# A change to a kernel

A Trainium2 kernel in Tile for eight cores. Each change is traced through the code before it is run; then its result is given, and at the end why.

## The inputs

From the reference program:

~~~python
kernel_name = 'mk_conv_seq_d2_conv_nchw128_r2_e094ff'
~~~

The reference program's inputs, by name, type and shape, before any split over the cores:

~~~text
x: bfloat16 [32, 64, 56, 56]
L0_conv_w1: bfloat16 [64, 64, 3, 3]
L0_conv_gamma1: bfloat16 [64]
L0_conv_beta1: bfloat16 [64]
L0_conv_w2: bfloat16 [64, 64, 3, 3]
L0_conv_gamma2: bfloat16 [64]
L0_conv_beta2: bfloat16 [64]
L1_conv_a: bfloat16 [64]
L1_conv_b: bfloat16 [64]
L1_conv_alpha_table: bfloat16 [32, 8]
L1_conv_mix: bfloat16 [64, 8]
L1_conv_id_gain: bfloat16 [64]
L1_conv_bias: bfloat16 [64]
~~~

## The kernel

This version passes the check below.

~~~python
import math
import numpy as np
import concourse.bass as bass
from concourse import mybir
from concourse.act_funcs import IDENTITY_SAT240 as SAT
from concourse.kernels.custom_comms.operand import DstId, remote_transfer
from concourse.libnrt import (
    TRN2_NUM_CORES_PER_NODE,
    PhysicalAddress,
    get_dma_mask_from_physical,
    logical_to_physical_core_id,
)
F32 = mybir.dt.float32
F16 = mybir.dt.float16
BF16 = mybir.dt.bfloat16
ACT = mybir.ActivationFunctionType
ALU = mybir.AluOpType
PSUM = bass.MemoryType.PSUM
AX = mybir.AxisListType
NCORES = 8
NI = 4
H = 56
HW = H * H
SL = 29
WP = 57
GROUPS = [list(range(NCORES))]
NQ = 4
UC = 784
MAGIC = 1.5 * 2.0**23
ENGS = 8
def input_shard_spec():
    return {"x": (("core_a", "core_b", "hbm"), None, None, None)}
def _mask(rank, ps, pd):
    free = get_dma_mask_from_physical(ps, pd)
    prefer = [e for e in range(16) if free >> e & 1]
    if rank < 4:
        prefer.sort(key=lambda e: (e // 4) % 2)
    assert len(prefer) >= ENGS
    return sum(1 << e for e in prefer[:ENGS])
def _constants():
    k = np.arange(128)
    parts = {}
    parts["I"] = (k[:, None] % 64 == np.arange(64)[None]).astype(np.float16)
    parts["f1"] = (k[:, None] % 64 == k[None] % 64) / 16.0
    parts["f2"] = (k[:, None] % 16 == k[None] % 16) / 64.0
    img, par, c = k // 32, k // 16 % 2, k % 16
    m = np.arange(64)
    parts["mp"] = np.concatenate(
        [
            (img[:, None] == m[None] // 16) & (c[:, None] == m[None] % 16) & (par[:, None] == p)
            for p in range(2)
        ],
        axis=1,
    )
    s1 = (k[:, None] == k[None] % 64) * 1.0
    sq = np.concatenate([(k[:, None] == 16 * q + k[None] % 16) * 1.0 for q in range(NQ)], axis=1)
    parts["sel"] = np.concatenate([s1, sq], axis=1)
    return {n: v.astype(np.float16) for n, v in parts.items()}
def kernel(tc, ins, outs):
    nc = tc.nc
    x = ins["x"]
    out = outs[0]
    V = nc.vector
    cms = []
    def enter(cm):
        cms.append(cm)
        return cm.__enter__()
    pp = enter(tc.sbuf_pool(name="persist", bufs=1))
    hh = pp.tile([128, NI * 28 * WP + 3], F16, name="hh")
    c2 = pp.tile([128, NQ, 28, H], F16, name="c2")
    xq = pp.tile([128, NQ, 28 * H], BF16, name="xq")
    W1 = pp.tile([128, 6, NQ, 2, 16], F16, name="W1")
    We = pp.tile([128, 6, NQ, 2, 16], F16, name="We")
    pa_cm = tc.sbuf_pool(name="pa", bufs=1)
    pa = pa_cm.__enter__()
    stage = [pa.tile([128, 57, H], BF16, name=f"stage{n}") for n in range(NI)]
    xp = pa.tile([128, NI * SL * WP + 3], BF16, name="xp")
    wn = pa.tile([64, 2, 576], BF16, name="wn")
    ws = pa.tile([64, 2, 3, 5, 64], BF16, name="ws")
    W0 = pa.tile([128, 6, 128], BF16, name="W0")
    c1 = pa.tile([128, NI, 28, H], F32, name="c1")
    cst_np = _constants()
    order = ("I", "f1", "f2", "mp", "sel")
    offs, tot = {}, 0
    for nm in order:
        offs[nm] = tot
        tot += cst_np[nm].shape[1]
    cd = nc.inline_tensor(np.concatenate([cst_np[nm] for nm in order], axis=1), name="cons")
    cs = pp.tile([128, tot], F16, name="cs")
    I64h = pp.tile([128, 64], F16, name="I64h")
    def cget(nm, lo, hi):
        return cs[:, offs[nm] + lo : offs[nm] + hi]
    nc.sync.dma_start(out=wn[:, 0, :], in_=ins["L0_conv_w1"].rearrange("o i a b -> o (i a b)"))
    nc.scalar.dma_start(out=I64h[:], in_=cd[:, 0:64])
    for n in range(NI):
        for r in range(2):
            o = 1 - r
            cuts = ((0, 20), (20, 56)) if n == 0 else ((0, 56),)
            for lo, hi in cuts:
                (nc.sync if r == 0 else nc.scalar).dma_start(
                    out=stage[n][64 * r : 64 * r + 64, lo + o : hi + o, :],
                    in_=x[n, :, lo:hi, :],
                )
        if n == 0:
            nc.sync.dma_start(out=cs[:], in_=cd[:])
            nc.scalar.dma_start(
                out=wn[:, 1, :], in_=ins["L0_conv_w2"].rearrange("o i a b -> o (i a b)")
            )
    names = (
        "L0_conv_gamma1",
        "L0_conv_beta1",
        "L0_conv_gamma2",
        "L0_conv_beta2",
        "L1_conv_a",
        "L1_conv_b",
        "L1_conv_id_gain",
        "L1_conv_bias",
    )
    prm = pp.tile([64, 8], BF16, name="prm")
    mix = pp.tile([64, 8], BF16, name="mix")
    al = pp.tile([32, 8], BF16, name="al")
    for i, nm in enumerate(names):
        nc.sync.dma_start(out=prm[:, i : i + 1], in_=ins[nm].rearrange("(p o) -> p o", o=1))
    nc.sync.dma_start(out=mix[:], in_=ins["L1_conv_mix"][:, :])
    nc.sync.dma_start(out=al[:], in_=ins["L1_conv_alpha_table"][:, :])
    for q in range(NQ):
        for h in range(2):
            for n in range(NI):
                nc.sync.dma_start(
                    out=xq[64 * h + 16 * n : 64 * h + 16 * n + 16, q, :],
                    in_=x[n, 16 * q : 16 * q + 16, 28 * h : 28 * h + 28, :].rearrange(
                        "c a b -> c (a b)"
                    ),
                )
    xps = xp[:, : NI * SL * WP].rearrange("p (n s w) -> p n s w", n=NI, s=SL)
    hps = hh[:, : NI * 28 * WP].rearrange("p (n s w) -> p n s w", n=NI, s=28)
    V.memset(ws[:, 0], 0.0)
    V.memset(xps[:, :, :, 0:1], 0.0)
    V.memset(xp[:, NI * SL * WP :], 0.0)
    for n in range(NI):
        nc.gpsimd.memset(stage[n][0:64, 0, :], 0.0)
        nc.gpsimd.memset(stage[n][64:128, 56, :], 0.0)
    nc.gpsimd.memset(ws[:, 1], 0.0)
    nc.gpsimd.memset(hps[:, :, :, 0:1], 0.0)
    nc.gpsimd.memset(hh[:, NI * 28 * WP :], 0.0)
    nc.gpsimd.memset(We[:], 0.0)
    kb = pp.tile([128, 2], F32, name="kb")
    nc.gpsimd.memset(kb[:, 0:1], -23.0 / 48.0)
    nc.gpsimd.memset(kb[:, 1:2], 23.0 / 48.0)
    I64b = pp.tile([128, 64], BF16, name="I64b")
    V.tensor_copy(I64b[:], I64h[:])
    psw_cm = tc.tile_pool(name="psw", bufs=1, space=PSUM)
    psw = psw_cm.__enter__()
    def sign(i):
        nc.scalar.activation(
            ws[:, i, :, 1:4, :],
            wn[:, i, :].rearrange("p (c a b) -> p b a c", a=3, b=3),
            ACT.Sign,
        )
    def weights(i):
        pw = psw.tile([128, 2, 512], F32, name="pw")
        for kt in range(2):
            for kx in range(3):
                for p in range(2):
                    base = 2 * kt + 1 - p
                    nc.tensor.matmul(
                        pw[:, kt, (kx * 2 + p) * 64 : (kx * 2 + p) * 64 + 64],
                        ws[:, i, kx, base : base + 2, :].rearrange("p a c -> p (a c)"),
                        I64b[0:64, :],
                        start=True,
                        stop=True,
                    )
        return pw
    sign(0)
    pw = weights(0)
    V.tensor_copy(W0[:, 0:3, :], pw[:, 0, 0:384].rearrange("k (x m) -> k x m", x=3))
    nc.scalar.copy(W0[:, 3:6, :], pw[:, 1, 0:384].rearrange("k (x m) -> k x m", x=3))
    for n in range(NI):
        for lo, hi in ((0, 10), (10, 29)) if n == 0 else ((0, 29),):
            V.tensor_copy(
                xps[:, n, lo:hi, 1:57],
                stage[n][:, 2 * lo : 2 * hi - 1 : 2, :],
            )
    def win(t, slot, dx, ns):
        o = slot * WP + dx
        return t[:, o : o + ns * WP].rearrange("p (s w) -> p s w", w=WP)[:, :, 0:H]
    psc_cm = tc.tile_pool(name="psc", bufs=3, space=PSUM)
    psc = psc_cm.__enter__()
    stats1 = pp.tile([128, 16, 6], F32, name="stats1")
    def conv1(n):
        for t in range(4):
            ps = psc.tile([128, 512], F32, name="psconv")
            pv = ps[:, 0:392].rearrange("p (s w) -> p s w", w=H)
            for kt in range(2):
                for kx in range(3):
                    nc.tensor.matmul(
                        pv,
                        W0[:, kt * 3 + kx, :],
                        win(xp, n * SL + 7 * t + kt, kx, 7),
                        start=(kt == 0 and kx == 0),
                        stop=(kt == 1 and kx == 2),
                    )
            V.bn_stats(stats1[:, n * 4 + t, :], ps[:, 0:392])
            nc.scalar.copy(c1[:, n, 7 * t : 7 * t + 7, :], pv)
    conv1(0)
    conv1(1)
    sign(1)
    pw = weights(1)
    for kt in range(2):
        src = pw[:, kt, 0:384].rearrange("k (x p q c) -> k x q p c", x=3, p=2, q=NQ)
        for p in range(2):
            nc.scalar.copy(W1[:, 3 * kt : 3 * kt + 3, :, p, :], src[:, :, :, p, :])
        nc.gpsimd.tensor_copy(
            We[:, 3 * kt : 3 * kt + 3, :, kt, :], W1[:, 3 * kt : 3 * kt + 3, :, kt, :]
        )
    fold = pp.tile([128, 256], F32, name="fold")
    nc.gpsimd.tensor_copy(fold[:], cget("f1", 0, 256))
    sel = pp.tile([64, 640], BF16, name="sel")
    nc.gpsimd.tensor_copy(sel[:], cs[0:64, offs["sel"] : offs["sel"] + 640])
    pm = psw.tile([128, 512], F32, name="pm")
    nc.tensor.matmul(pm[0:8, :], mix[:], sel[:, 128:640], start=True, stop=True)
    mixT = pp.tile([8, 512], BF16, name="mixT")
    nc.scalar.copy(mixT[:], pm[0:8, :])
    pq = psw.tile([128, 256], F32, name="pq")
    nc.tensor.matmul(pq[0:8, 0:32], al[:], I64b[0:32, 0:32], start=True, stop=True)
    alT = pp.tile([8, 32], BF16, name="alT")
    nc.scalar.copy(alT[:], pq[0:8, 0:32])
    for j in range(NQ + 1):
        nc.tensor.matmul(
            pq[:, 32 + 8 * j : 40 + 8 * j], sel[:, 128 * j : 128 * j + 128], prm[:],
            start=True, stop=True,
        )
    for q in range(NQ):
        nc.tensor.matmul(
            pq[:, 128 + 32 * q : 160 + 32 * q], mixT[:, 128 * q : 128 * q + 128], alT[:],
            start=True, stop=True,
        )
    prmf = pp.tile([128, NQ + 1, 8], F32, name="prmf")
    nc.scalar.copy(prmf[:].rearrange("p a b -> p (a b)"), pq[:, 32:72])
    beta = pp.tile([128, NQ, 32], F32, name="beta")
    nc.scalar.copy(beta[:].rearrange("p a b -> p (a b)"), pq[:, 128:256])
    conv1(2)
    conv1(3)
    qs = [((k // 3) - 5, (k // 3) - 5, (k // 3) - 4)[k % 3] for k in range(31)]
    lo_d = nc.inline_tensor(
        np.tile(np.array([q - 0.5 for q in qs], np.float32), (128, NQ)), name="lows"
    )
    lows = pp.tile([128, NQ, 31], F32, name="lows_sb")
    nc.sync.dma_start(out=lows[:].rearrange("p a b -> p (a b)"), in_=lo_d[:])
    G = nc.gpsimd
    db = pp.tile([128, NQ, 31], F16, name="db")
    G.tensor_tensor(db[:], beta[:, :, 1:32], beta[:, :, 0:31], ALU.subtract)
    D = pp.tile([128, NQ, 32, 64], F16, name="D")
    for q in range(NQ):
        G.tensor_tensor(
            D[:, q, 0:31, :],
            I64h[:].unsqueeze(1).to_broadcast([128, 31, 64]),
            db[:, q, :].unsqueeze(2).to_broadcast([128, 31, 64]),
            ALU.mult,
        )
        G.tensor_scalar(D[:, q, 31, :], I64h[:], prmf[:, q + 1, 6:7], None, ALU.mult)
    IS = pp.tile([128, 6, 64], F16, name="IS")
    for i, f in enumerate((1.0, 2.0, -1.0, -2.0, 0.25, -0.25)):
        G.tensor_scalar(IS[:, i, :], I64h[:], f, None, ALU.mult)
    dl = pp.tile([128, NQ, 31], F32, name="dl")
    cst = pp.tile([128, NQ], F32, name="cst")
    AC = pp.tile([128, NQ, 2], F32, name="AC")
    pss_cm = tc.tile_pool(name="pss", bufs=1, space=PSUM)
    pss = pss_cm.__enter__()
    def bn_send(mvs, li):
        nq = len(mvs)
        send = pp.tile([128, nq, 2], F32, name=f"send{li}")
        recv = pp.tile([128, NCORES, nq * 2], F32, name=f"recv{li}")
        for i, mv in enumerate(mvs):
            V.tensor_copy(send[:, i, 0:1], mv[:, 0:1])
            V.scalar_tensor_tensor(
                send[:, i, 1:2], mv[:, 0:1], mv[:, 0:1], mv[:, 1:2], ALU.mult, ALU.add
            )
        with tc.collective(replica_groups=GROUPS, shared_outs=[recv[:]], sems=1) as cc:
            (sem,) = cc.sems
            cc.remote_dma_broadcast_einops(
                recv[:], send[:].rearrange("p a b -> p (a b)"), remote_sem=sem,
                repeat="R p f -> S p R f",
            )
            cc.wait_inc(sem, 16, acquire=[recv[:]])
        return recv
    def bn_fold(recv, nq, fi, gb, li, pt):
        tot = pp.tile([128, nq * 2], F32, name=f"tot{li}")
        st = pp.tile([128, 6, nq], F32, name=f"st{li}")
        V.tensor_reduce(
            out=tot[:], in_=recv[:].rearrange("p r f -> p f r"), op=ALU.add, axis=AX.X
        )
        nc.tensor.matmul(
            pt[:, 0 : 2 * nq], fold[:, 128 * fi : 128 * fi + 128], tot[:], start=True, stop=True
        )
        mean = pp.tile([128, 2 * nq], F32, name=f"mean{li}")
        V.tensor_copy(mean[:], pt[:, 0 : 2 * nq])
        mn = mean[:].rearrange("p (a b) -> p b a", b=2)
        V.tensor_mul(st[:, 0, :], mn[:, 0], mn[:, 0])
        V.tensor_sub(st[:, 1, :], mn[:, 1], st[:, 0, :])
        V.tensor_scalar(st[:, 1, :], st[:, 1, :], 0.0, 1e-5, ALU.max, ALU.add)
        nc.scalar.activation(st[:, 2, :], st[:, 1, :], ACT.Sqrt)
        V.reciprocal(st[:, 3, :], st[:, 2, :])
        V.tensor_mul(st[:, 4, :], st[:, 3, :], gb[0])
        V.tensor_mul(st[:, 0, :], mn[:, 0], st[:, 4, :])
        V.tensor_sub(st[:, 5, :], gb[1], st[:, 0, :])
        return st
    mv1 = pp.tile([128, 2], F32, name="mv1")
    V.bn_aggr(mv1[:], stats1[:].rearrange("p a b -> p (a b)"))
    recv1 = bn_send([mv1], 0)
    V.tensor_mul(dl[:], db[:], lows[:])
    for q in range(NQ):
        V.tensor_reduce(out=cst[:, q : q + 1], in_=dl[:, q, :], op=ALU.add, axis=AX.X)
    V.tensor_sub(cst[:], beta[:, :, 0], cst[:])
    V.tensor_add(cst[:], cst[:], prmf[:, 1:, 7])
    V.tensor_scalar(AC[:], prmf[:, 1:, 4:6], 15.5 / 3.0, None, ALU.mult)
    st1 = bn_fold(recv1, 1, 0, (prmf[:, 0, 0:1], prmf[:, 0, 1:2]), 0, pss.tile([128, 8], F32, name="pt"))
    s1, b1 = st1[:, 4, :], st1[:, 5, :]
    tmpf = pa.tile([128, 2, 10, H], F16, name="tmpf")
    for lo, hi in ((0, 10), (10, 19), (19, 28)):
        for n in (0, 1):
            nc.scalar.activation(
                hps[:, n, lo:hi, 1:57], c1[:, n, lo:hi, :], ACT.Relu, bias=b1, scale=s1
            )
        for n in (2, 3):
            V.tensor_scalar(
                tmpf[:, n - 2, 0 : hi - lo, :], c1[:, n, lo:hi, :], s1, b1, ALU.mult, ALU.add
            )
            V.tensor_scalar(
                hps[:, n, lo:hi, 1:57], tmpf[:, n - 2, 0 : hi - lo, :], 0.0, None, ALU.max
            )
    pss_cm.__exit__(None, None, None)
    psc_cm.__exit__(None, None, None)
    psw_cm.__exit__(None, None, None)
    pa_cm.__exit__(None, None, None)
    pb = enter(tc.sbuf_pool(name="pb", bufs=1))
    psy = enter(tc.tile_pool(name="psy", bufs=1, space=PSUM))
    pse = enter(tc.tile_pool(name="pse", bufs=2, space=PSUM))
    psc_cm = tc.tile_pool(name="psc2", bufs=1, space=PSUM)
    psc = psc_cm.__enter__()
    stats2 = pp.tile([128, NQ, 4, 6], F32, name="stats2")
    mv2 = pp.tile([128, NQ, 2], F32, name="mv2")
    Ds2 = pp.tile([128, NQ, 2, 64], F16, name="Ds2")
    bnst = {}
    def conv2(q):
        for t in range(3):
            ps = psc.tile([128, 512], F32, name="psA" if t % 2 == 0 else "psB")
            pv = ps[:, 0:504].rearrange("p (s w) -> p s w", w=H)
            for kt in range(2):
                for kx in range(3):
                    for n in range(NI):
                        nc.tensor.matmul(
                            pv[32 * n : 32 * n + 32],
                            W1[:, kt * 3 + kx, q].rearrange("k p c -> k (p c)"),
                            win(hh, n * 28 + 9 * t + kt, kx, 9),
                            start=(kt == 0 and kx == 0),
                            stop=(kt == 1 and kx == 2),
                        )
            V.bn_stats(stats2[:, q, t, :], ps[:, 0:504])
            nc.scalar.copy(c2[:, q, 9 * t : 9 * t + 9, :], pv)
            yield
        ps = psc.tile([128, 512], F32, name="psB")
        pv = ps[:, 0:H].rearrange("p (s w) -> p s w", w=H)
        for p in range(2):
            for kx in range(3):
                for n in range(NI):
                    nc.tensor.matmul(
                        pv[32 * n : 32 * n + 32],
                        We[:, p * 3 + kx, q].rearrange("k p c -> k (p c)"),
                        win(hh, n * 28 + (27 if p == 0 else 0), kx, 1),
                        start=(p == 0 and kx == 0),
                        stop=(p == 1 and kx == 2),
                    )
        V.bn_stats(stats2[:, q, 3, :], ps[:, 0:H])
        nc.scalar.copy(c2[:, q, 27:28, :], pv)
        V.bn_aggr(mv2[:, q, :], stats2[:, q].rearrange("p a b -> p (a b)"))
        yield
    def scale2(qlist, recv, li):
        nq = len(qlist)
        q0 = qlist[0]
        st = bn_fold(
            recv, nq, 1, (prmf[:, 1 + q0 : 1 + q0 + nq, 2], prmf[:, 1 + q0 : 1 + q0 + nq, 3]), li,
            pse.tile([128, 2, 512], F32, name="e")[:, 0, 0:8],
        )
        for i, q in enumerate(qlist):
            V.tensor_scalar(
                Ds2[:, q].rearrange("p a b -> p (a b)"), cget("mp", 0, 128),
                st[:, 4, i : i + 1], None, ALU.mult,
            )
            bnst[q] = st[:, 5, i : i + 1]
    def tmp():
        return pb.tile([128, UC], F16, name="tmp", bufs=12)
    state = {}
    def chain(u):
        q, t2 = u // 2, u % 2
        vps = pse.tile([128, 2, 512], F32, name="e")
        for b in range(2):
            for h in range(2):
                o = (14 * t2 + 7 * b) * H
                nc.tensor.matmul(
                    vps[64 * h : 64 * h + 64, b, 0:392],
                    I64b[64 * h : 64 * h + 64, :],
                    xq[64 * h : 64 * h + 64, q, o : o + 392],
                    start=True,
                    stop=False,
                )
            todo = {}
            for h in range(2):
                todo[h] = []
                r0 = 28 * h + 14 * t2 + 7 * b
                vv = vps[64 * h : 64 * h + 64, b, 0:392].rearrange("p (s w) -> p s w", w=H)
                for par in range(2):
                    rows = [r for r in range(r0, r0 + 7) if r % 2 == 1 - par]
                    if rows[0] == 0:
                        todo[h].append((vv[:, 0:1, :], par, 27, 1))
                        rows = rows[1:]
                    s = (rows[0] - 1) // 2 if par == 0 else rows[0] // 2 - 1
                    k0 = rows[0] - r0
                    todo[h].append((vv[:, k0 : k0 + 2 * len(rows) - 1 : 2, :], par, s, len(rows)))
            for i in range(max(len(v) for v in todo.values())):
                for h in range(2):
                    if i < len(todo[h]):
                        o_, par, s, ns = todo[h][i]
                        nc.tensor.matmul(
                            o_, Ds2[:, q, par, :], c2[:, q, s : s + ns, :],
                            start=False, stop=(i == len(todo[h]) - 1),
                        )
        xo = pb.tile([128, UC], F16, name="xo", bufs=3)
        nc.scalar.activation(
            xo[:].rearrange("p (b f) -> p b f", b=2), vps[:, :, 0:392], ACT.Relu, bias=bnst[q]
        )
        w = tmp()
        nc.scalar.activation(
            w[:], xo[:], SAT, bias=AC[:, q, 1:2], scale=AC[:, q, 0:1]
        )
        yield
        r, z, cl, d = tmp(), tmp(), tmp(), tmp()
        V.tensor_scalar(r[:], w[:], MAGIC, MAGIC, ALU.add, ALU.subtract)
        V.tensor_tensor(z[:], w[:], r[:], ALU.subtract)
        Z2 = tmp()
        nc.scalar.activation(Z2[:], z[:], ACT.Square, scale=3.0)
        V.tensor_scalar(cl[:], z[:], -1.0 / 6.0, 1.0 / 6.0, ALU.max, ALU.min)
        V.tensor_tensor(d[:], z[:], cl[:], ALU.subtract)
        D2 = tmp()
        nc.scalar.activation(D2[:], d[:], ACT.Square, scale=math.sqrt(6.75))
        yield
        Q, ZQ = tmp(), tmp()
        V.tensor_scalar(Q[:], Z2[:], -0.5, 0.625, ALU.mult, ALU.add)
        V.tensor_tensor(ZQ[:], z[:], Q[:], ALU.mult)
        yield
        D3, Dp = tmp(), tmp()
        V.tensor_tensor(D3[:], D2[:], d[:], ALU.mult)
        V.tensor_scalar(Dp[:], D3[:], 0.0, None, ALU.max)
        yield
        E = pb.tile([128, 3, UC], F16, name="E", bufs=2)
        sums = (
            (0, ((w, 0), (ZQ, 2), (Z2, 4), (Dp, 3))),
            (1, ((w, 0), (ZQ, 1), (D3, 1))),
            (2, ((w, 0), (ZQ, 2), (Z2, 5), (D3, 3), (Dp, 1))),
        )
        for m, terms in sums:
            eps = pse.tile([128, 2, 512], F32, name="e")
            for i, (t, wi) in enumerate(terms):
                for b in range(2):
                    for h in range(2):
                        nc.tensor.matmul(
                            eps[64 * h : 64 * h + 64, b, 0:392],
                            IS[64 * h : 64 * h + 64, wi, :],
                            t[64 * h : 64 * h + 64, 392 * b : 392 * b + 392],
                            start=(i == 0),
                            stop=(i == len(terms) - 1),
                        )
            kw = {} if m == 1 else {"bias": kb[:, 0:1] if m == 0 else kb[:, 1:2]}
            nc.scalar.activation(
                E[:, m, :].rearrange("p (b f) -> p b f", b=2), eps[:, :, 0:392],
                ACT.Identity, **kw,
            )
            yield
        state[u] = (xo, E)
    def clips(u):
        q = u // 2
        xo, E = state.pop(u)
        yps = psy.tile([128, 2, 512], F32, name="y")
        def accum(k, feat, start, stop):
            for rr in range(2):
                for cc_ in range(2):
                    nc.tensor.matmul(
                        yps[64 * cc_ : 64 * cc_ + 64, rr, 0:392],
                        D[64 * rr : 64 * rr + 64, q, k, :],
                        feat[64 * rr : 64 * rr + 64, 392 * cc_ : 392 * cc_ + 392],
                        start=start,
                        stop=stop,
                    )
        accum(31, xo[:], True, False)
        for win_ in range(11):
            lo, hi = (0, 2) if win_ == 0 else (1, 3) if win_ == 10 else (0, 3)
            f = pb.tile([128, 3, UC], F16, name="feat", bufs=4)
            qv = float(win_ - 5)
            V.tensor_scalar(
                f[:, lo:hi, :], E[:, lo:hi, :], qv - 0.5, qv + 0.5, ALU.max, ALU.min
            )
            for m in range(lo, hi):
                k = (3 * win_ + 1, 3 * win_, 3 * (win_ - 1) + 2)[m]
                accum(k, f[:, m, :], False, win_ == 10 and m == hi - 1)
            yield
        O = pb.tile([128, 2, 392], BF16, name="O", bufs=3)
        nc.scalar.activation(O[:], yps[:, :, 0:392], ACT.Identity, bias=cst[:, q : q + 1])
        state[u] = O
        yield
    ov = out.rearrange("(R n) (q c) h w -> q R n c (h w)", R=NCORES, q=NQ)
    def gather(u):
        O = state.pop(u)
        q, t2 = u // 2, u % 2
        recv = pb.tile([128, NCORES, 2, 392], BF16, name="recv", bufs=4)
        with tc.collective(replica_groups=GROUPS, shared_outs=[recv[:]], sems=2) as cc:
            sem, passed = cc.sems
            told = cc.remote_sem_update_broadcast(passed).ins
            for arm in tc.SwitchCoreId(
                [mybir.EngineType.Pool, mybir.EngineType.SP], n=4 * TRN2_NUM_CORES_PER_NODE
            ):
                rank = arm.logical % NCORES
                pd = logical_to_physical_core_id(
                    arm.logical - rank, arm.node_id_4, trn_type="TRN2"
                )
                pa_ = PhysicalAddress.from_phys(pd)
                cc.remote_dma_fused(
                    [
                        remote_transfer(
                            dst_ids=[DstId(rid=pa_.rid, pnc=pa_.pnc)],
                            dma_engine_mask=_mask(rank, arm.pa.phys, pd),
                            remote_sem=sem.sem,
                            src=O[:].rearrange("p r f -> p (r f)"),
                            dst=recv[:, rank].rearrange("p r f -> p (r f)"),
                        )
                    ]
                )
                if rank == 0:
                    cc.wait_inc(sem, ENGS * NCORES, acquire=[recv[:]])
                    for R in range(NCORES):
                        for cp in range(2):
                            o0 = (14 * t2 + 7 * cp) * H
                            nc.sync.dma_start(
                                out=ov[q, R].rearrange("n c (h f) -> n c h f", h=2)[
                                    :, :, :, o0 : o0 + 392
                                ].rearrange("n c h f -> n c h f"),
                                in_=recv[64 * cp : 64 * cp + 64, R],
                            )
            cc.wait_inc(passed, told.remote_sem_inc(), acquire=[recv[:]])
    def run(*gens):
        gens = list(gens)
        while gens:
            for g in list(gens):
                if next(g, StopIteration) is StopIteration:
                    gens.remove(g)
    run(conv2(0))
    recv_a = bn_send([mv2[:, 0]], 1)
    run(conv2(1))
    run(conv2(2))
    scale2([0], recv_a, 1)
    run(conv2(3), chain(0))
    recv_b = bn_send([mv2[:, 1], mv2[:, 2], mv2[:, 3]], 2)
    psc_cm.__exit__(None, None, None)
    psy2 = enter(tc.tile_pool(name="psy2", bufs=1, space=PSUM))
    ypools = [psy, psy2]
    NU = 2 * NQ
    for u in range(NU):
        psy = ypools[u % 2]
        g = [clips(u)]
        if u + 1 < NU:
            if u == 1:
                scale2([1, 2, 3], recv_b, 2)
            g.append(chain(u + 1))
        run(*g)
        gather(u)
    for cm in reversed(cms):
        cm.__exit__(None, None, None)
~~~

## The check

Each version is built for the chip and then run in the instruction-level simulator with its race detector on. The run must end, and the outputs must be finite and agree with the reference within bounds. A version can fail by a data race, a semaphore race, a deadlock, NaN or inf, wrong values, a read of memory that it has not written, or a refusal by the build. The simulator fills memory that was never written with NaN and refuses most reads of bytes that still belong to an earlier tile. Tile gives a tile its slot at its first write; tiles of one tag take their slots in the order in which the code first writes them, while other ready work may be reordered; a deadlock over slots is found when the kernel is built. The race detector takes semaphore waits and drains, with what follows from them, as order. Queue order serves between TensorE's matmuls and transposes, except in the row-tile case below; on another engine it does not order a compute instruction's write after an earlier compute instruction's read, whatever the distance. It also counts as data races, when nothing orders them, two engines on one PSUM bank and 32-partition quadrant, reads included; two matmuls from different row tiles of one tiling mode into one bank and quadrant; and two Pool instructions in which different Q7 cores both read or both write the same 16 partitions, the cores being counted from each operand's start partition. A wait on an engine's compute instruction covers its earlier compute instructions. Most reads of SBUF or PSUM bytes last written under another tensor's name are refused, padding included.

## Change 1, to the kernel above

~~~diff
--- before.py
+++ after.py
@@ -333,6 +333,10 @@
     psc_cm.__exit__(None, None, None)
     psw_cm.__exit__(None, None, None)
     pa_cm.__exit__(None, None, None)
+    ms = tc.manual_schedule(
+        engines={mybir.EngineType.PE, mybir.EngineType.Activation, mybir.EngineType.DVE}
+    )
+    ms.__enter__()
     pb = enter(tc.sbuf_pool(name="pb", bufs=1))
     psy = enter(tc.tile_pool(name="psy", bufs=1, space=PSUM))
     pse = enter(tc.tile_pool(name="pse", bufs=2, space=PSUM))
@@ -388,10 +392,12 @@
                 st[:, 4, i : i + 1], None, ALU.mult,
             )
             bnst[q] = st[:, 5, i : i + 1]
-    def tmp():
-        return pb.tile([128, UC], F16, name="tmp", bufs=12)
-    state = {}
-    def chain(u):
+    def tile16(name, bufs):
+        return pb.tile([128, UC], F16, name=name, bufs=bufs)
+    def sub(t, b):
+        return t[:, 392 * b : 392 * b + 392]
+    st_ = {}
+    def p_v(u):
         q, t2 = u // 2, u % 2
         vps = pse.tile([128, 2, 512], F32, name="e")
         for b in range(2):
@@ -425,91 +431,116 @@
                             o_, Ds2[:, q, par, :], c2[:, q, s : s + ns, :],
                             start=False, stop=(i == len(todo[h]) - 1),
                         )
-        xo = pb.tile([128, UC], F16, name="xo", bufs=3)
+        xo = tile16("xo", 4)
         nc.scalar.activation(
             xo[:].rearrange("p (b f) -> p b f", b=2), vps[:, :, 0:392], ACT.Relu, bias=bnst[q]
         )
-        w = tmp()
+        w = tile16("w", 3)
+        nc.scalar.activation(w[:], xo[:], SAT, bias=AC[:, q, 1:2], scale=AC[:, q, 0:1])
+        st_[u] = {"xo": xo, "w": w}
+    def p_r(u):
+        s = st_[u]
+        s["r"] = tile16("r", 2)
+        V.tensor_scalar(s["r"][:], s["w"][:], MAGIC, MAGIC, ALU.add, ALU.subtract)
+    def p_z(u):
+        s = st_[u]
+        s["z"] = tile16("z", 2)
+        V.tensor_tensor(s["z"][:], s["w"][:], s["r"][:], ALU.subtract)
+        s["Z2"] = tile16("Z2", 2)
+        nc.scalar.activation(s["Z2"][:], s["z"][:], ACT.Square, scale=3.0)
+    def p_cl(u):
+        s = st_[u]
+        s["cl"] = tile16("cl", 1)
+        V.tensor_scalar(s["cl"][:], s["z"][:], -1.0 / 6.0, 1.0 / 6.0, ALU.max, ALU.min)
+    def p_d(u):
+        s = st_[u]
+        s["d"] = tile16("d", 2)
+        V.tensor_tensor(s["d"][:], s["z"][:], s["cl"][:], ALU.subtract)
+        s["D2"] = tile16("D2", 2)
+        nc.scalar.activation(s["D2"][:], s["d"][:], ACT.Square, scale=math.sqrt(6.75))
+    def p_q(u):
+        s = st_[u]
+        s["Q"] = tile16("Q", 1)
+        V.tensor_scalar(s["Q"][:], s["Z2"][:], -0.5, 0.625, ALU.mult, ALU.add)
+    def p_zq(u):
+        s = st_[u]
+        s["ZQ"] = tile16("ZQ", 2)
+        V.tensor_tensor(s["ZQ"][:], s["z"][:], s["Q"][:], ALU.mult)
+    def p_d3(u):
+        s = st_[u]
+        s["D3"] = tile16("D3", 2)
+        V.tensor_tensor(s["D3"][:], s["D2"][:], s["d"][:], ALU.mult)
+    def p_dp(u):
+        s = st_[u]
+        s["Dp"] = tile16("Dp", 2)
+        V.tensor_scalar(s["Dp"][:], s["D3"][:], 0.0, None, ALU.max)
+    SUMS = (
+        (("w", 0), ("ZQ", 2), ("Z2", 4), ("Dp", 3)),
+        (("w", 0), ("ZQ", 1), ("D3", 1)),
+        (("w", 0), ("ZQ", 2), ("Z2", 5), ("D3", 3), ("Dp", 1)),
+    )
+    def p_e(u, m):
+        s = st_[u]
+        if m == 0:
+            s["E"] = pb.tile([128, 3, UC], F16, name="E", bufs=2)
+        eps = pse.tile([128, 2, 512], F32, name="e")
+        for i, (t, wi) in enumerate(SUMS[m]):
+            for h in range(2):
+                for b in range(2):
+                    nc.tensor.matmul(
+                        eps[64 * b : 64 * b + 64, h, 0:392],
+                        IS[64 * h : 64 * h + 64, wi, :],
+                        sub(s[t], b)[64 * h : 64 * h + 64],
+                        start=(i == 0),
+                        stop=(i == len(SUMS[m]) - 1),
+                    )
+        kw = {} if m == 1 else {"bias": kb[:, 0:1] if m == 0 else kb[:, 1:2]}
         nc.scalar.activation(
-            w[:], xo[:], SAT, bias=AC[:, q, 1:2], scale=AC[:, q, 0:1]
-        )
-        yield
-        r, z, cl, d = tmp(), tmp(), tmp(), tmp()
-        V.tensor_scalar(r[:], w[:], MAGIC, MAGIC, ALU.add, ALU.subtract)
-        V.tensor_tensor(z[:], w[:], r[:], ALU.subtract)
-        Z2 = tmp()
-        nc.scalar.activation(Z2[:], z[:], ACT.Square, scale=3.0)
-        V.tensor_scalar(cl[:], z[:], -1.0 / 6.0, 1.0 / 6.0, ALU.max, ALU.min)
-        V.tensor_tensor(d[:], z[:], cl[:], ALU.subtract)
-        D2 = tmp()
-        nc.scalar.activation(D2[:], d[:], ACT.Square, scale=math.sqrt(6.75))
-        yield
-        Q, ZQ = tmp(), tmp()
-        V.tensor_scalar(Q[:], Z2[:], -0.5, 0.625, ALU.mult, ALU.add)
-        V.tensor_tensor(ZQ[:], z[:], Q[:], ALU.mult)
-        yield
-        D3, Dp = tmp(), tmp()
-        V.tensor_tensor(D3[:], D2[:], d[:], ALU.mult)
-        V.tensor_scalar(Dp[:], D3[:], 0.0, None, ALU.max)
-        yield
-        E = pb.tile([128, 3, UC], F16, name="E", bufs=2)
-        sums = (
-            (0, ((w, 0), (ZQ, 2), (Z2, 4), (Dp, 3))),
-            (1, ((w, 0), (ZQ, 1), (D3, 1))),
-            (2, ((w, 0), (ZQ, 2), (Z2, 5), (D3, 3), (Dp, 1))),
-        )
-        for m, terms in sums:
-            eps = pse.tile([128, 2, 512], F32, name="e")
-            for i, (t, wi) in enumerate(terms):
-                for b in range(2):
-                    for h in range(2):
-                        nc.tensor.matmul(
-                            eps[64 * h : 64 * h + 64, b, 0:392],
-                            IS[64 * h : 64 * h + 64, wi, :],
-                            t[64 * h : 64 * h + 64, 392 * b : 392 * b + 392],
-                            start=(i == 0),
-                            stop=(i == len(terms) - 1),
-                        )
-            kw = {} if m == 1 else {"bias": kb[:, 0:1] if m == 0 else kb[:, 1:2]}
-            nc.scalar.activation(
-                E[:, m, :].rearrange("p (b f) -> p b f", b=2), eps[:, :, 0:392],
-                ACT.Identity, **kw,
-            )
-            yield
-        state[u] = (xo, E)
-    def clips(u):
+            s["E"][:, m, :].rearrange("p (b f) -> p b f", b=2), eps[:, :, 0:392],
+            ACT.Identity, **kw,
+        )
+    def p_clip(u, win_):
         q = u // 2
-        xo, E = state.pop(u)
-        yps = psy.tile([128, 2, 512], F32, name="y")
-        def accum(k, feat, start, stop):
-            for rr in range(2):
-                for cc_ in range(2):
+        s = st_[u]
+        if win_ == 0:
+            s["y"] = ypool[0].tile([128, 2, 512], F32, name="y")
+            for b in range(2):
+                for h in range(2):
                     nc.tensor.matmul(
-                        yps[64 * cc_ : 64 * cc_ + 64, rr, 0:392],
-                        D[64 * rr : 64 * rr + 64, q, k, :],
-                        feat[64 * rr : 64 * rr + 64, 392 * cc_ : 392 * cc_ + 392],
-                        start=start,
-                        stop=stop,
+                        s["y"][64 * h : 64 * h + 64, b, 0:392],
+                        D[64 * h : 64 * h + 64, q, 31, :],
+                        sub(s["xo"], b)[64 * h : 64 * h + 64],
+                        start=True,
+                        stop=False,
                     )
-        accum(31, xo[:], True, False)
-        for win_ in range(11):
-            lo, hi = (0, 2) if win_ == 0 else (1, 3) if win_ == 10 else (0, 3)
-            f = pb.tile([128, 3, UC], F16, name="feat", bufs=4)
-            qv = float(win_ - 5)
-            V.tensor_scalar(
-                f[:, lo:hi, :], E[:, lo:hi, :], qv - 0.5, qv + 0.5, ALU.max, ALU.min
-            )
-            for m in range(lo, hi):
-                k = (3 * win_ + 1, 3 * win_, 3 * (win_ - 1) + 2)[m]
-                accum(k, f[:, m, :], False, win_ == 10 and m == hi - 1)
-            yield
+        lo, hi = (0, 2) if win_ == 0 else (1, 3) if win_ == 10 else (0, 3)
+        f = pb.tile([128, 3, UC], F16, name="feat", bufs=4)
+        qv = float(win_ - 5)
+        V.tensor_scalar(
+            f[:, lo:hi, :], s["E"][:, lo:hi, :], qv - 0.5, qv + 0.5, ALU.max, ALU.min
+        )
+        for m in range(lo, hi):
+            k = (3 * win_ + 1, 3 * win_, 3 * (win_ - 1) + 2)[m]
+            last = win_ == 10 and m == hi - 1
+            for b in range(2):
+                for h in range(2):
+                    nc.tensor.matmul(
+                        s["y"][64 * h : 64 * h + 64, b, 0:392],
+                        D[64 * b : 64 * b + 64, q, k, :],
+                        f[64 * b : 64 * b + 64, m, 392 * h : 392 * h + 392],
+                        start=False,
+                        stop=last,
+                    )
+    def p_o(u):
+        s = st_[u]
         O = pb.tile([128, 2, 392], BF16, name="O", bufs=3)
-        nc.scalar.activation(O[:], yps[:, :, 0:392], ACT.Identity, bias=cst[:, q : q + 1])
-        state[u] = O
-        yield
+        nc.scalar.activation(
+            O[:], s["y"][:, :, 0:392], ACT.Identity, bias=cst[:, u // 2 : u // 2 + 1]
+        )
+        s["O"] = O
     ov = out.rearrange("(R n) (q c) h w -> q R n c (h w)", R=NCORES, q=NQ)
     def gather(u):
-        O = state.pop(u)
+        O = st_.pop(u)["O"]
         q, t2 = u // 2, u % 2
         recv = pb.tile([128, NCORES, 2, 392], BF16, name="recv", bufs=4)
         with tc.collective(replica_groups=GROUPS, shared_outs=[recv[:]], sems=2) as cc:
@@ -536,41 +567,67 @@
                 )
                 if rank == 0:
                     cc.wait_inc(sem, ENGS * NCORES, acquire=[recv[:]])
-                    for R in range(NCORES):
-                        for cp in range(2):
-                            o0 = (14 * t2 + 7 * cp) * H
+                    for h in range(2):
+                        o0 = (28 * h + 14 * t2) * H
+                        for n in range(NI):
+                            p0 = 64 * h + 16 * n
                             nc.sync.dma_start(
-                                out=ov[q, R].rearrange("n c (h f) -> n c h f", h=2)[
-                                    :, :, :, o0 : o0 + 392
-                                ].rearrange("n c h f -> n c h f"),
-                                in_=recv[64 * cp : 64 * cp + 64, R],
+                                out=ov[q, :, n, :, o0 : o0 + UC].rearrange("R c f -> c R f"),
+                                in_=recv[p0 : p0 + 16].rearrange("p R b f -> p R (b f)"),
                             )
             cc.wait_inc(passed, told.remote_sem_inc(), acquire=[recv[:]])
-    def run(*gens):
-        gens = list(gens)
-        while gens:
-            for g in list(gens):
-                if next(g, StopIteration) is StopIteration:
-                    gens.remove(g)
-    run(conv2(0))
+    NU = 2 * NQ
+    ypool = [psy]
+    PLAN = {
+        0: [(p_cl, 1)],
+        1: [(p_d, 1), (p_q, 1)],
+        2: [(p_zq, 1), (p_v, 2)],
+        3: [(p_d3, 1)],
+        4: [(p_dp, 1)],
+        5: [(lambda u: p_e(u, 0), 1)],
+        6: [(lambda u: p_e(u, 1), 1)],
+        7: [(lambda u: p_e(u, 2), 1)],
+        8: [(p_r, 2)],
+        9: [(p_z, 2)],
+    }
+    for _ in conv2(0):
+        pass
     recv_a = bn_send([mv2[:, 0]], 1)
-    run(conv2(1))
-    run(conv2(2))
+    for _ in conv2(1):
+        pass
+    for _ in conv2(2):
+        pass
     scale2([0], recv_a, 1)
-    run(conv2(3), chain(0))
+    c = conv2(3)
+    for f in (p_v, p_r, p_z):
+        f(0)
+    next(c)
+    for f in (p_cl, p_d, p_q):
+        f(0)
+    next(c)
+    for f in (p_zq, p_d3, p_dp, p_v):
+        f(0 if f is not p_v else 1)
+    next(c)
+    p_e(0, 0)
+    next(c)
     recv_b = bn_send([mv2[:, 1], mv2[:, 2], mv2[:, 3]], 2)
+    p_e(0, 1)
+    p_e(0, 2)
+    p_r(1)
+    p_z(1)
     psc_cm.__exit__(None, None, None)
     psy2 = enter(tc.tile_pool(name="psy2", bufs=1, space=PSUM))
-    ypools = [psy, psy2]
-    NU = 2 * NQ
     for u in range(NU):
-        psy = ypools[u % 2]
-        g = [clips(u)]
-        if u + 1 < NU:
-            if u == 1:
+        ypool[0] = (psy, psy2)[u % 2]
+        for i in range(11):
+            p_clip(u, i)
+            if u == 0 and i == 1:
                 scale2([1, 2, 3], recv_b, 2)
-            g.append(chain(u + 1))
-        run(*g)
+            for f, k in PLAN.get(i, ()):
+                if u + k < NU:
+                    f(u + k)
+        p_o(u)
         gather(u)
+    ms.__exit__(None, None, None)
     for cm in reversed(cms):
         cm.__exit__(None, None, None)
~~~

### Trace

1. Hunks, in order.
 - A `tc.manual_schedule` over PE, Activation and DVE opens before `pb`, and closes before the pools do.
 - `tmp()` (one tag, 12 slots) becomes per-name tags `w` 3, `r`, `z`, `Z2`, `d`, `D2`, `ZQ`, `D3`, `Dp` 2 each, `cl` and `Q` 1 each; `xo` goes from 3 slots to 4. `chain` is split into `p_v` … `p_e`.
 - `p_e` writes `eps[64*b:…, h]` instead of `eps[64*h:…, b]`, in the two banks of an `e` slot.
 - `clips` becomes `p_clip`/`p_o`. The skip term writes `y[64*h:…, b]` from `D[64*h:…]` and `xo`. The feature terms write `y[64*h:…, b]` from `D[64*b:…]` and `f[64*b:…]`.
 - `gather` stores 8 DMAs of `[16, 8, 784]` instead of 16. Its collective and semaphores stay.
 - `run` is replaced by a straight order with `PLAN`.

2. Could the fixed order deadlock over slots? PSUM `e` has two slots. Each `p_v` and `p_e` is followed at once by its ACT reader, and `scale2` reads its tile with `V.tensor_copy(mean…)` right after the matmul. So each slot's reader precedes the slot's next writer in code order.
 - Prelude: `p_v(0)`, `p_v(1)`, `p_e(0,0)`, `p_e(0,1)`, `p_e(0,2)`. No writer needs a reader that comes later.
 - Middle trip, u=3: window 0 `p_cl(4)`, window 1 `p_d(4)`, `p_q(4)`, window 2 `p_zq(4)`, `p_v(5)`, windows 5–7 `p_e(4,·)`, windows 8–9 `p_r(5)`, `p_z(5)`. `w(5)` takes the third slot at most: `w(3)` had its last read in `p_e(3,2)`, during u=2. `Z2(5)` at window 9 takes the slot of `Z2(3)`, last read in `p_e(3,2)`.
 - `E(4)` at window 5 takes the slot of `E(2)`, last read at window 10 of u=2. `E(3)` holds the other.
 - `cl(4)` is read at window 1, before `cl(5)`. `Q` likewise at window 2. `xo(u+2)` at window 2 leaves `xo(u+1)`, `xo(u+2)` live, within 4.
 - Last trip, u=7: `u + k < NU` drops every entry.
 No cycle appears.

3. Is every value made before its use? `scale2([1, 2, 3], …)` runs at u=0, window 1, and `p_v(2)` (q=1) comes at window 2. `p_v(1)` is q=0, covered by `scale2([0], …)`. `p_r(1)` and `p_z(1)` run before `p_cl(1)`. `conv2(3)` yields four times and four `next(c)` calls reach its `bn_aggr`, before `bn_send(… 2)`. Closed.

4. Space: growth in `pb` is 25 tiles of 1568 bytes against 15, so 15,680 bytes. `pb` is then 39,200 + `E` 9,408 + `feat` 18,816 + `O` 4,704 + `recv` 50,176 = 122,304 bytes. The large persistent tiles (`hh` 12,774, `c2` and `xq` 12,544 each, `D` 16,384, and roughly 12 KiB of smaller ones) bring it to about 189,000, against about 212,992 usable. It fits. PSUM is 2 + 4 + 2 banks, and `psy2` takes the two banks that `psc2` gave up.

5. Do the layouts still agree? `xo` holds partition 64h + 16n + c, free (b, f). In `p_e`, `IS[64 * h…]` with `sub(s[t], b)[64 * h…]` lands in `eps[64*b…, h]`, so `E` holds partition 64b + j, free (h, f). `p_clip` reads `f[64 * b…, m, 392 * h…]`, block b and half h, and writes `y[64*h…, b]`. The skip term writes half h, block b to the same place. `D` repeats over the two partition halves (`I64h` is modulo 64, `prmf` and `beta` modulo 16). The sums agree.
 The output takes `recv[p0 : p0 + 16]` with p0 = 64h + 16n to row offset 28h + 14·t2, with (b f) being 784 contiguous values. That is the right place.

6. Row tiles in `p_e`: the operand start 64h is the row tile, and the bank is h. Row tile 0 writes only bank 0 and row tile 1 only bank 1, for each column half. No bank and quadrant gets two row tiles. The previous tile in the slot was read by ACT or DVE, and the new first write waits on that release. Closed.

7. Row tiles in `p_v`: `I64b[64 * h…]` writes partitions 64h of bank b, so a given quadrant sees one 64-row tile. The later `Ds2` matmuls use all 128 rows, another tiling mode. These lines are unchanged.

8. Row tiles in `y`: does one quadrant of one bank get both? The skip term:
 `s["y"][64 * h : 64 * h + 64, b, 0:392]` with `D[64 * h : 64 * h + 64, q, 31, :]`.
 - b=0, h=0: row tile 0, bank 0, quadrants 0–1.
 - b=0, h=1: row tile 1 (start 64), bank 0, quadrants 2–3.
 - b=1, h=0: row tile 0, bank 1, quadrants 0–1.
 - b=1, h=1: row tile 1, bank 1, quadrants 2–3.
 The feature terms: `D[64 * b : 64 * b + 64, q, k, :]` into the same slice.
 - b=0, h=1: row tile 0, bank 0, quadrants 2–3.
 - b=1, h=0: row tile 1, bank 1, quadrants 0–1.
 So bank 0, quadrants 2–3, is first written by row tile 1 and then by row tile 0. Bank 1, quadrants 0–1, is the mirror case. Both are 64×64 matmuls, one tiling mode. The old `accum` used `D[64 * rr…]` into bank `rr` for `xo` as well as for features, so each bank had one row tile.

9. Does some wait order the skip matmuls before window 0's feature matmuls? The feature matmuls wait for DVE's `f`. For u=0 that `tensor_scalar` needs `E(0)` from ACT, whose matmuls come earlier on PE than the skip matmuls. For u=3 its `feat` slot release covers matmuls of u=2, also earlier. Nothing on DVE or ACT reads `y` until `p_o(u)` after window 10. No PE instruction lies between the two groups, so no wait can carry the completion of the skip matmuls back to PE. For `y(u)` itself, the slot wait is on `p_o(u-2)`, again earlier.

10. Would queue order suffice? The Trainium skill's PSUM page says that different row tiles cannot access one PSUM bank at the same time and that software must synchronise them, and that two TensorE writes from different row tiles of one tiling mode into one bank × quadrant raise a collision. The check excludes row tiles from TensorE queue order. The automatic same-tensor dependence between two TensorE instructions is queue order only. The manual schedule fixes issue order and adds no semaphore visible in the printed lines. The pair stays unordered, in every unit from u=0.

11. The rest of `gather`: `passed` and `sem` are waited on as before, and the eight stores read `recv` after `cc.wait_inc(sem, ENGS * NCORES, …)`, with `passed` holding back reuse as before. `O` has three slots, `recv` four, unchanged. Nothing new.

12. Forecast: slots, space, layouts and the output stores appear sound, and the numbers would agree if the matmuls stayed in order. The fault in steps 8–10 holds on every schedule: the skip term of `y` at (b=0, h=1) from row tile 1, and the window 0 feature matmul from row tile 0, meet in bank 0, quadrants 2–3, with no wait between. The race detector should report it as a PSUM conflict at the first unit.

Verdict before the run: it fails with a data race (chance of passing: 6 in 100).

### Result

The version failed with a data race.

~~~text
concourse.bass_interp.WorkerRaceCondition: Worker process crashed during simulation: 1 (exit code 1), 2 (exit code 1), 3 (exit code 1), 4 (exit code 1), 5 (exit code 1), 6 (exit code 1), 7 (exit code 1), 8 (exit code 1)
Worker 1 raised bass_rust.PsumBankConflict: PSUM bank conflict (core 0): PE WRITE(y_1104) and the earlier PE WRITE(y_1104) both use PSUM bank 0, partitions 64-95, and nothing orders them: the earlier instruction is PE instruction #1182 and engine PE is only synchronized with PE instructions through #1138. PSUM collision: two Tensor Engine matmuls from different row tiles (stationary operands at SBUF partitions 64 and 0, tiling mode 64x64) write the same PSUM bank quadrant (partitions 64-127 and 64-127) without ordering. The PE array runs different row tiles of one tiling mode concurrently; on  [cut]
Prior Instruction I-1106 :  PE Matmult out=[dt.float32@y_1104_set+65536:[[1024, 64], [1, 392]]] in=[dt.float16@xo_877_set+50176:[[784, 64], [1, 392]], dt.float16@D_416_set+526272:[[8192, 64], [1, 64]]] start_tensor_calc=True stop_tensor_calc=False tile_size=(64, 64) tile_position=(64, 64) ldweights=False  layer=timed_kernel
Current Instruction I-1112 :  PE Matmult out=[dt.float32@y_1104_set+65536:[[1024, 64], [1, 392]]] in=[dt.float16@feat_1109_set+392:[[2352, 64], [1, 392]], dt.float16@D_416_set+64:[[8192, 64], [1, 64]]] start_tensor_calc=False stop_tensor_calc=False tile_size=(64, 64) tile_position=(0, 64) ldweights=False  layer=timed_kernel
Prior Instruction Traceback:
File "kernel.py", line 623, in kernel
p_clip(u, i)
File "kernel.py", line 509, in p_clip
nc.tensor.matmul(
~~~

## Trying a fix

Steps 8 to 10 found it: I-1106 is the skip matmul (`xo`, row tile 64) and I-1112 a window 0 feature matmul (row tile 0), both into `y_1104` bank 0, upper quadrants. One row tile per quadrant is needed; untransposing `E` gives it and keeps the `y` layout that `gather` stores.

~~~diff
--- before.py
+++ after.py
@@ -489,5 +489,5 @@
                 for b in range(2):
                     nc.tensor.matmul(
-                        eps[64 * b : 64 * b + 64, h, 0:392],
+                        eps[64 * h : 64 * h + 64, b, 0:392],
                         IS[64 * h : 64 * h + 64, wi, :],
                         sub(s[t], b)[64 * h : 64 * h + 64],
@@ -527,6 +527,6 @@
                     nc.tensor.matmul(
                         s["y"][64 * h : 64 * h + 64, b, 0:392],
-                        D[64 * b : 64 * b + 64, q, k, :],
-                        f[64 * b : 64 * b + 64, m, 392 * h : 392 * h + 392],
+                        D[64 * h : 64 * h + 64, q, k, :],
+                        f[64 * h : 64 * h + 64, m, 392 * b : 392 * b + 392],
                         start=False,
                         stop=last,
~~~

`E` now holds partition half h and free block b, like `xo`. Skip and feature terms both write `y[64*h…, b]` from row tile h, so each bank quadrant sees one row tile, as `p_v` already does. Both sums and the eight stores keep their places, and slots and space are untouched. The risk left is a later fault in the manual schedule or the stores, which the stop at the first unit hid. Chance of passing: 87 in 100.

The patched version passed the check.

The pass confirms that slots and stores were sound behind the first fault; the patched version was not run on a chip. The patch cures the fault and adds no wait. It gives up the transposed `E` of `p_e`, while the eight contiguous stores stay. "One row tile per quadrant is needed" is too strong: a wait between the two groups would also serve. No other printed place needs mending.

## Why change 1 failed

The deciding rule is the check's own: queue order serves between TensorE instructions, except between matmuls of different row tiles of one tiling mode into one bank and quadrant. Before the change both terms of `accum` took the row tile from `rr`, which also picked the bank.

Such writes can go wrong on a chip too: the Trainium skill's PSUM page reports them measured on trn2, with error 1004 at four or more fp32 columns per matmul.

The trace in hindsight. The forecast was right. Step 8 decided it by listing row tile, bank and quadrants for both terms; steps 9 and 10 showed that neither a wait nor queue order helps.

Recounted: 25 tiles of 1568 bytes are 39,200, the `pb` sum is 122,304, and the growth over 15 tiles is 15,680. `D` at 4·32·64·2 bytes is 16,384.

Step 4's rough 12 KiB for the small persistent tiles is somewhat low: the printed tiles come to about 14,000 bytes, which makes the total about 191,000, still within the limit. The patched version changes no tile's size. Its pass also settles the doubts over slots and stores, as far as a simulator can; the layout of `E` it tests is the untransposed one.

To carry over. When matmuls that accumulate into one PSUM tile change which index picks the stationary operand's start partition, tabulate row tile, bank and quadrant for every group that writes the tile, since TensorE queue order does not cover different row tiles of one tiling mode.
